# A change to a kernel

A Trainium2 kernel in Tile for eight cores. Each change is traced through the code before it is run; then its result is given, and at the end why.

## The inputs

From the reference program:

~~~python
kernel_name = 'mk_macaron_d1_jaxref_r8_6a0c5b'
~~~

The reference program's inputs, by name, type and shape, before any split over the cores:

~~~text
L0_attn_x: bfloat16 [8, 512, 128]
L0_attn_Wq: bfloat16 [128, 128]
L0_attn_bq: bfloat16 [128]
L0_attn_Wk: bfloat16 [128, 128]
L0_attn_bk: bfloat16 [128]
L0_attn_Wv: bfloat16 [128, 128]
L0_attn_bv: bfloat16 [128]
L0_attn_Wo: bfloat16 [128, 128]
L0_attn_bo: bfloat16 [128]
L0_ffn_Wg: bfloat16 [128, 8]
L0_ffn_W1: bfloat16 [8, 128, 512]
L0_ffn_b1: bfloat16 [8, 512]
L0_ffn_W2: bfloat16 [8, 512, 128]
L0_ffn_b2: bfloat16 [8, 128]
L0_ffn_Ws1: bfloat16 [128, 512]
L0_ffn_bs1: bfloat16 [512]
L0_ffn_Ws2: bfloat16 [512, 128]
L0_ffn_bs2: bfloat16 [128]
~~~

## The kernel

This version passes the check below.

~~~python
import numpy as np
import concourse.bass as bass
import concourse.tile as tile
from concourse import mybir
from concourse.masks import make_identity
AF = mybir.ActivationFunctionType
OP = mybir.AluOpType
F32 = mybir.dt.float32
BF = mybir.dt.bfloat16
D = 128
FF = 512
NE = 8
NT = 4
NH = 16
HD = 8
SCALE = float(1.0 / np.sqrt(HD))
def input_shard_spec():
    return {"L0_attn_x": (("core_a", "core_b", "hbm"), None, None)}
def kernel(tc, ins, outs):
    nc = tc.nc
    out = outs[0]
    x_in = ins["L0_attn_x"]
    pools = []
    def pool(name, bufs, **kw):
        cm = tc.tile_pool(name=name, bufs=bufs, **kw)
        pools.append(cm)
        return cm.__enter__()
    nc.scalar.preload_act_table_set("natural_log_exp_and_others")
    cst = pool("cst", 1)
    wk = pool("wk", 3)
    ppool = pool("pp", 1)
    psS = pool("psS", 1, space=bass.MemoryType.PSUM)
    psH = pool("psH", 2, space=bass.MemoryType.PSUM)
    psY = pool("psY", 2, space=bass.MemoryType.PSUM)
    x_sb = cst.tile([128, NT, D], BF, name="x_sb")
    nc.sync.dma_start(out=x_sb[:], in_=x_in[0].rearrange("(t p) d -> p t d", p=128))
    W1r = cst.tile([128, NE + 1, FF], BF, name="W1r")
    W2s = cst.tile([128, NE + 1, 4, D], BF, name="W2s")
    wqkvg = cst.tile([128, 400], BF, name="wqkvg")
    w1 = ins["L0_ffn_W1"]
    w2 = ins["L0_ffn_W2"]
    nc.scalar.dma_start(out=wqkvg[:, 384:392], in_=ins["L0_ffn_Wg"][:, :])
    for g in range(4):
        nc.sync.dma_start(out=W1r[:, 2 * g:2 * g + 2, :], in_=w1[2 * g:2 * g + 2].rearrange("e d f -> d e f"))
        nc.scalar.dma_start(out=W2s[:, 2 * g:2 * g + 2, :, :],
                            in_=w2[2 * g:2 * g + 2].rearrange("e (p j) d -> p e j d", j=4))
    nc.sync.dma_start(out=W1r[:, NE, :], in_=ins["L0_ffn_Ws1"][:, :])
    nc.scalar.dma_start(out=W2s[:, NE, :, :], in_=ins["L0_ffn_Ws2"].rearrange("(p j) d -> p j d", j=4))
    nc.sync.dma_start(out=wqkvg[:, 0:128], in_=ins["L0_attn_Wq"][:, :])
    nc.sync.dma_start(out=wqkvg[:, 128:256], in_=ins["L0_attn_Wk"][:, :])
    nc.sync.dma_start(out=wqkvg[:, 256:384], in_=ins["L0_attn_Wv"][:, :])
    Wo = cst.tile([128, D], BF, name="Wo")
    nc.sync.dma_start(out=Wo[:], in_=ins["L0_attn_Wo"][:, :])
    brow = cst.tile([1, NE + 1, 128, 4], BF, name="brow")
    bqkv = cst.tile([1, 384], BF, name="bqkv")
    b2p = cst.tile([128, D], BF, name="b2p")
    bo_bc = cst.tile([128, D], BF, name="bo_bc")
    nc.gpsimd.dma_start(out=brow[:, 0:NE], in_=ins["L0_ffn_b1"].rearrange("(o e) (p j) -> o e p j", o=1, j=4))
    nc.gpsimd.dma_start(out=brow[:, NE], in_=ins["L0_ffn_bs1"].rearrange("(o p j) -> o p j", o=1, j=4))
    nc.gpsimd.memset(b2p[:], 0.0)
    nc.gpsimd.dma_start(out=bqkv[:, 0:128], in_=ins["L0_attn_bq"].rearrange("(o d) -> o d", o=1))
    nc.gpsimd.dma_start(out=bqkv[:, 128:256], in_=ins["L0_attn_bk"].rearrange("(o d) -> o d", o=1))
    nc.gpsimd.dma_start(out=bqkv[:, 256:384], in_=ins["L0_attn_bv"].rearrange("(o d) -> o d", o=1))
    nc.gpsimd.dma_start(out=b2p[0:NE, :], in_=ins["L0_ffn_b2"][:, :])
    nc.gpsimd.dma_start(out=b2p[NE:NE + 1, :], in_=ins["L0_ffn_bs2"].rearrange("(o d) -> o d", o=1))
    nc.gpsimd.dma_start(out=bo_bc[:], in_=ins["L0_attn_bo"].rearrange("(o d) -> o d", o=1).broadcast_to([128, D]))
    ident = cst.tile([128, 128], BF, name="ident")
    make_identity(nc, ident[:])
    cen = cst.tile([128, 128], BF, name="cen")
    nc.vector.tensor_copy(cen[:], ident[:])
    nc.vector.memset(cen[0:1, :], -1.0)
    nc.vector.memset(cen[0:1, 0:1], 0.0)
    eps = cst.tile([128, 1], F32, name="eps")
    nc.vector.memset(eps[:], 1e-5)
    xn = [[cst.tile([128, D], BF, name=f"xn{s}_{i}") for i in range(NT)] for s in range(3)]
    ct = [[cst.tile([128, D], BF, name=f"ct{s}_{i}") for i in range(NT)] for s in range(2)]
    for s in range(3):
        for i in range(NT):
            nc.gpsimd.memset(xn[s][i][:, 0:1], 1.0)
    for s in range(2):
        for i in range(NT):
            nc.gpsimd.memset(ct[s][i][:], 0.0)
            nc.gpsimd.memset(ct[s][i][:, NE:NE + 1], 1.0)
    vaug = [cst.tile([128, NH, HD + 1], BF, name=f"va{i}") for i in range(NT)]
    for i in range(NT):
        nc.gpsimd.memset(vaug[i][:, :, HD:HD + 1], 1.0)
    W1p = cst.tile([128, NE + 1, 4, 128], BF, name="W1p")
    wc = cst.tile([128, 392], BF, name="wc")
    for k, e in enumerate(list(range(NE + 1))):
        ps = psH.tile([128, 512], F32, name="h")
        nc.tensor.matmul(ps[:], lhsT=cen[:], rhs=W1r[:, e, :], start=True, stop=True)
        nc.scalar.copy(out=W1p[:, e, :, :], in_=ps[:].rearrange("q (p j) -> q j p", j=4))
        nc.gpsimd.tensor_copy(W1p[0:1, e, :, :], brow[:, e].rearrange("o p j -> o j p"))
    ps = psH.tile([128, 512], F32, name="h")
    nc.tensor.matmul(ps[:, 0:392], lhsT=cen[:], rhs=wqkvg[:, 0:392], start=True, stop=True)
    nc.scalar.copy(out=wc[:], in_=ps[:, 0:392])
    nc.gpsimd.tensor_copy(wc[0:1, 0:384], bqkv[:])
    wqm = cst.tile([128, 4, 4, 4, HD], BF, name="wqm")
    nc.gpsimd.memset(wqm[:], 0.0)
    for m in range(4):
        nc.gpsimd.tensor_copy(wqm[:, m, :, m, :], wc[:, 0:128].rearrange("p (j m d) -> p j m d", j=4, m=4)[:, :, m, :])
    def layernorm_T(xt, s, i):
        st = wk.tile([128, 6], F32, name="st")
        nc.vector.bn_stats(out=st[:], in_=xt)
        mv = wk.tile([128, 2], F32, name="mv")
        nc.vector.bn_aggr(out=mv[:], in_=st[:])
        rs = wk.tile([128, 1], F32, name="rs")
        nc.scalar.activation(rs[:], mv[:, 1:2], AF.Ln, bias=eps[:], scale=1.0)
        nc.scalar.activation(rs[:], rs[:], AF.Exp, scale=-0.5)
        n = xn[s][i]
        nc.vector.tensor_scalar(out=n[:, 1:D], in0=xt[:, 1:D], scalar1=mv[:, 0:1], scalar2=rs[:],
                                op0=OP.subtract, op1=OP.mult)
        tp = psY.tile([128, 128], BF, name="tp")
        nc.tensor.transpose(tp[:], n[:], ident[:])
        xT = wk.tile([128, 128], BF, name=f"xT{s}", bufs=4)
        nc.vector.tensor_copy(xT[:], tp[:])
        return xT
    def ffn(xT, xt, s, i, acc_out, act_set, bg):
        lg = psY.tile([128, 128], F32, name="tp")
        nc.tensor.matmul(lg[:, 0:NE], lhsT=xT[:], rhs=wc[:, 384:392], start=True, stop=True)
        mx = wk.tile([128, 8], F32, name="mx")
        nc.vector.max(out=mx[:], in_=lg[:, 0:NE])
        nm = wk.tile([128, 1], F32, name="nm")
        nc.vector.tensor_scalar_mul(nm[:], mx[:, 0:1], -1.0)
        ex = wk.tile([128, NE], F32, name="ex")
        nc.scalar.activation(ex[:], lg[:, 0:NE], AF.Exp, bias=nm[:])
        ce = wk.tile([128, NE], F32, name="ce")
        den = wk.tile([128, 1], F32, name="den")
        nc.vector.scalar_tensor_tensor(out=ce[:], in0=lg[:, 0:NE], scalar=mx[:, 1:2], in1=ex[:],
                                       op0=OP.is_ge, op1=OP.mult, accum_out=den[:])
        rd = wk.tile([128, 1], F32, name="rd")
        nc.vector.reciprocal(rd[:], den[:])
        ch = wk.tile([128, NE], F32, name="ch")
        nc.vector.tensor_scalar(out=ch[:], in0=ce[:], scalar1=rd[:], scalar2=0.5, op0=OP.mult, op1=OP.mult)
        cti = ct[s][i]
        nc.vector.tensor_scalar(out=cti[:, 0:NE], in0=ce[:], scalar1=rd[:], scalar2=None, op0=OP.mult)
        tp = psY.tile([128, 128], BF, name="tp")
        nc.tensor.transpose(tp[:], cti[:], ident[:])
        ctT = wk.tile([128, 128], BF, name="ctT")
        nc.vector.tensor_copy(ctT[:], tp[:])
        acc = xt
        for k in range(NE + 1):
            for f in bg.get(k, ()):
                f()
            h = psH.tile([128, 4, 128], F32, name="h")
            for j in range(4):
                nc.tensor.matmul(h[:, j, :], lhsT=W1p[:, k, j, :], rhs=xT[:], start=True, stop=True)
            hs = wk.tile([128, 4, 128], BF, name="hs")
            if k in act_set:
                nc.scalar.activation(hs[:], h[:], AF.Relu)
            else:
                nc.vector.tensor_scalar_max(hs[:], h[:], 0.0)
            y = psY.tile([128, 128], F32, name="tp")
            for j in range(4):
                nc.tensor.matmul(y[:], lhsT=hs[:, j, :], rhs=W2s[:, k, j, :], start=(j == 0),
                                 stop=(j == 3 and k < NE))
            if k == NE:
                nc.tensor.matmul(y[:], lhsT=ctT[:], rhs=b2p[:], start=False, stop=True)
                a2 = acc_out
                sc = 0.5
            else:
                a2t = wk.tile([128, 128], F32, name="acc")
                a2 = a2t[:]
                sc = ch[:, k:k + 1]
            nc.vector.scalar_tensor_tensor(out=a2, in0=y[:], scalar=sc, in1=acc, op0=OP.mult, op1=OP.add)
            acc = a2
    KT = [None] * NT
    QM = [None] * NT
    def qkv(xT, i):
        q = psH.tile([128, 4, 128], F32, name="h")
        for m in range(4):
            nc.tensor.matmul(q[:, m, :], lhsT=wqm[:, m].rearrange("p j m d -> p (j m d)"), rhs=xT[:], start=True, stop=True)
        qs = cst.tile([128, 4, 128], BF, name=f"qs{i}")
        nc.vector.tensor_copy(qs[:], q[:])
        kv = psH.tile([128, 4, 128], F32, name="h")
        nc.tensor.matmul(kv[:, 0, :], lhsT=wc[:, 128:256], rhs=xT[:], start=True, stop=True)
        nc.tensor.matmul(kv[:, 1, :], lhsT=xT[:], rhs=wc[:, 256:384], start=True, stop=True)
        ks = cst.tile([128, 128], BF, name=f"ks{i}")
        nc.vector.tensor_copy(ks[:], kv[:, 0, :])
        nc.vector.tensor_copy(vaug[i][:, :, 0:HD], kv[:, 1, :].rearrange("p (h d) -> p h d", d=HD))
        QM[i] = qs
        KT[i] = ks
    PT = {}
    def unit(ki, qi):
        S = psS.tile([128, 4, 4, 128], F32, name="S")
        for j in range(4):
            nc.tensor.matmul(S[:, j], lhsT=KT[ki][32 * j:32 * j + 32, :], rhs=QM[qi][32 * j:32 * j + 32, :, :],
                             start=True, stop=True)
        P = ppool.tile([128, 4, 4, 128], BF, name=f"P{ki}{qi}")
        for u in range(2):
            nc.scalar.activation(P[:, 2 * u:2 * u + 2], S[:, 2 * u:2 * u + 2], AF.Exp, scale=SCALE)
        PT[ki, qi] = P
    def av(qi):
        cxt = psY.tile([128, NH, HD + 1], F32, name="tp")
        cx = cxt[:]
        for ki in range(NT):
            P = PT[ki, qi]
            for h in range(NH):
                nc.tensor.matmul(cx[:, h, :], lhsT=P[:, h // 4, h % 4, :], rhs=vaug[ki][:, h, :],
                                 start=(ki == 0 and h == 0), stop=(ki == NT - 1), skip_group_check=True)
        return cx
    def attn_out(cx, x1b, qi):
        r = wk.tile([128, NH], F32, name="r")
        nc.vector.reciprocal(r[:], cx[:, :, HD])
        cn = wk.tile([128, NH, HD], BF, name="cn")
        nc.vector.tensor_tensor(out=cn[:], in0=cx[:, :, 0:HD], in1=r[:].unsqueeze(2).broadcast_to([128, NH, HD]), op=OP.mult)
        tp = psY.tile([128, 128], BF, name="tp")
        nc.tensor.transpose(tp[:], cn[:].rearrange("p h d -> p (h d)"), ident[:])
        cT = wk.tile([128, 128], BF, name="cT")
        nc.vector.tensor_copy(cT[:], tp[:])
        o = psY.tile([128, 128], F32, name="tp")
        nc.tensor.matmul(o[:], lhsT=cT[:], rhs=Wo[:], start=True, stop=True)
        x2 = cst.tile([128, 128], F32, name=f"x2_{qi}")
        nc.vector.tensor_tensor(out=x2[:], in0=o[:], in1=x1b, op=OP.add)
        return x2
    x1 = []
    x1b = []
    x2s = {}
    fin = cst.tile([128, NT, D], BF, name="fin")
    def stage1(i, act, bg):
        xT = layernorm_T(x_sb[:, i, :], 0, i)
        x1t = cst.tile([128, 128], F32, name=f"x1_{i}")
        ffn(xT, x_sb[:, i, :], 0, i, x1t[:], act, bg)
        xb = cst.tile([128, 128], F32, name=f"x1b_{i}")
        nc.gpsimd.tensor_tensor(out=xb[:], in0=x1t[:], in1=bo_bc[:], op=OP.add)
        x1.append(x1t)
        x1b.append(xb)
        xT = layernorm_T(x1t[:], 1, i)
        qkv(xT, i)
    def stage3(i, act, bg):
        x2 = x2s[i]
        xT = layernorm_T(x2[:], 2, i)
        ffn(xT, x2[:], 1, i, fin[:, i, :], act, bg)
    def U(k, q):
        return lambda: unit(k, q)
    def A(q):
        def go():
            x2s[q] = attn_out(av(q), x1b[q][:], q)
        return go
    stage1(0, [0, 2, 4, 6, 8], {})
    stage1(1, [0, 2, 4, 6, 8], {2: [U(0, 0)]})
    stage1(2, [1, 4, 7], {1: [U(1, 0)], 3: [U(0, 1)], 6: [U(1, 1)]})
    stage1(3, [3, 6], {1: [U(2, 0)], 2: [U(2, 1)], 4: [U(0, 2)], 6: [U(1, 2)], 8: [U(2, 2)]})
    U(3, 0)()
    A(0)()
    U(3, 1)()
    stage3(0, [3, 6], {1: [U(3, 2)], 2: [A(1)], 4: [U(0, 3)], 6: [U(1, 3)], 7: [A(2)], 8: [U(2, 3)]})
    stage3(1, [1, 4, 7], {1: [U(3, 3)], 4: [A(3)]})
    stage3(2, [0, 2, 4, 6, 8], {})
    stage3(3, [0, 2, 4, 6, 8], {})
    every = cst.tile([128, 8, NT * D], BF, name="every")
    with tc.collective(replica_groups=[list(range(8))], shared_outs=[every[:]], sems=1) as cc:
        (recv,) = cc.sems
        cc.remote_dma_broadcast_einops(every[:], fin[:].rearrange("p t d -> p (t d)"), remote_sem=recv, repeat="R p f -> S p R f")
        cc.wait_inc(recv, 16, acquire=[every[:]])
    nc.sync.dma_start(out=out.rearrange("r (t p) d -> p r t d", p=128), in_=every[:].rearrange("p r (t d) -> p r t d", t=NT))
    for cm in reversed(pools):
        cm.__exit__(None, None, None)
~~~

## The check

Each version is built for the chip and then run in the instruction-level simulator with its race detector on. The run must end, and the outputs must be finite and agree with the reference within bounds. A version can fail by a data race, a semaphore race, a deadlock, NaN or inf, wrong values, a read of memory that it has not written, or a refusal by the build. The simulator fills memory that was never written with NaN and refuses most reads of bytes that still belong to an earlier tile. Tile gives a tile its slot at its first write; tiles of one tag take their slots in the order in which the code first writes them, while other ready work may be reordered; a deadlock over slots is found when the kernel is built. The race detector takes semaphore waits and drains, with what follows from them, as order. Queue order serves between TensorE's matmuls and transposes, except in the row-tile case below; on another engine it does not order a compute instruction's write after an earlier compute instruction's read, whatever the distance. It also counts as data races, when nothing orders them, two engines on one PSUM bank and 32-partition quadrant, reads included; two matmuls from different row tiles of one tiling mode into one bank and quadrant; and two Pool instructions in which different Q7 cores both read or both write the same 16 partitions, the cores being counted from each operand's start partition. A wait on an engine's compute instruction covers its earlier compute instructions. Most reads of SBUF or PSUM bytes last written under another tensor's name are refused, padding included.

## Change 1, to the kernel above

~~~diff
--- before.py
+++ after.py
@@ -8,12 +8,124 @@
 F32 = mybir.dt.float32
 BF = mybir.dt.bfloat16
 D = 128
+D1 = D - 1
 FF = 512
 NE = 8
 NT = 4
 NH = 16
 HD = 8
 SCALE = float(1.0 / np.sqrt(HD))
+class Task:
+    __slots__ = ("name", "engs", "deps", "emit", "banks", "free", "prio", "nd", "succ", "ready", "end", "eng", "where", "idx", "low")
+    def __init__(self, name, engs, deps, emit, banks=None, free=(), low=0.0):
+        self.name, self.engs, self.deps, self.emit = name, engs, deps, emit
+        self.banks, self.free, self.low = banks, free, low
+class Planner:
+    HOP = 200.0
+    def __init__(self):
+        self.tasks = {}
+        self.fixed = {}
+    def arrive(self, name, t):
+        self.fixed[name] = t
+    def add(self, name, engs, deps, emit, **kw):
+        assert name not in self.tasks, name
+        t = Task(name, engs, list(deps), emit, **kw)
+        t.idx = len(self.tasks)
+        self.tasks[name] = t
+    def plan(self, start):
+        T = self.tasks
+        for t in T.values():
+            t.succ, t.nd, t.ready, t.end = [], 0, 0.0, None
+        for t in T.values():
+            for d in t.deps:
+                if d in self.fixed:
+                    t.ready = max(t.ready, self.fixed[d])
+                else:
+                    T[d].succ.append(t)
+                    t.nd += 1
+        order = []
+        indeg = {n: t.nd for n, t in T.items()}
+        q = [t for t in T.values() if t.nd == 0]
+        while q:
+            t = q.pop()
+            order.append(t)
+            for u in t.succ:
+                indeg[u.name] -= 1
+                if indeg[u.name] == 0:
+                    q.append(u)
+        assert len(order) == len(T), [n for n in T if indeg[n]]
+        for t in reversed(order):
+            t.prio = min(t.engs.values()) + max([u.prio + self.HOP for u in t.succ], default=0.0)
+        free_at = dict(start)
+        bank_free = [0.0] * 8
+        holders = {}
+        avail = [t for t in T.values() if t.nd == 0]
+        out = []
+        now = 0.0
+        done = 0
+        while done < len(T):
+            best = None
+            for e in free_at:
+                if free_at[e] > now:
+                    continue
+                cand = None
+                for t in avail:
+                    if e not in t.engs or self.rdy(t, e) > now:
+                        continue
+                    key = (-(t.prio - t.low), t.idx)
+                    if cand is not None and key > cand[0]:
+                        continue
+                    w = self.place(t, bank_free, now) if t.banks else ()
+                    if w is None:
+                        continue
+                    cand = (key, t, w)
+                if cand is not None:
+                    best = (e, cand[1], cand[2])
+                    break
+            if best is None:
+                nxt = [v for v in free_at.values() if v > now]
+                nxt += [r for t in avail for e in t.engs for r in (self.rdy(t, e),) if r > now]
+                nxt += [b for b in bank_free if now < b < 1e17]
+                assert nxt, ("stuck", now, [t.name for t in avail])
+                now = min(nxt)
+                continue
+            e, t, w = best
+            avail.remove(t)
+            t.eng, t.where = e, w
+            t.end = now + t.engs[e]
+            free_at[e] = t.end
+            out.append((now, len(out), t, e, w))
+            for b in w:
+                bank_free[b] = 1e18
+            if w:
+                holders[t.name] = w
+            for f in t.free:
+                nm, part = f if isinstance(f, tuple) else (f, None)
+                for b in (holders[nm] if part is None else holders[nm][2 * part:2 * part + 2]):
+                    bank_free[b] = t.end + self.HOP
+            done += 1
+            for u in t.succ:
+                u.nd -= 1
+                if u.nd == 0:
+                    avail.append(u)
+        self.makespan = max(t.end for t in T.values())
+        return out
+    def rdy(self, t, e):
+        r = t.ready
+        for d in t.deps:
+            if d in self.fixed:
+                continue
+            p = self.tasks[d]
+            r = max(r, p.end + (self.HOP if p.eng != e else (0.0 if e == "PE" else 5.0)))
+        return r
+    @staticmethod
+    def place(t, bank_free, now):
+        if t.banks == "S":
+            return (0, 1, 2, 3) if all(bank_free[b] <= now for b in range(4)) else None
+        for b in ((4, 5, 6, 7, 0, 1, 2, 3) if t.banks == "any" else (4, 5, 6, 7)):
+            if bank_free[b] <= now:
+                return (b,)
+        return None
 def input_shard_spec():
     return {"L0_attn_x": (("core_a", "core_b", "hbm"), None, None)}
 def kernel(tc, ins, outs):
@@ -29,230 +141,354 @@
     cst = pool("cst", 1)
     wk = pool("wk", 3)
     ppool = pool("pp", 1)
-    psS = pool("psS", 1, space=bass.MemoryType.PSUM)
-    psH = pool("psH", 2, space=bass.MemoryType.PSUM)
-    psY = pool("psY", 2, space=bass.MemoryType.PSUM)
+    psum = pool("psum", 1, space=bass.MemoryType.PSUM)
     x_sb = cst.tile([128, NT, D], BF, name="x_sb")
-    nc.sync.dma_start(out=x_sb[:], in_=x_in[0].rearrange("(t p) d -> p t d", p=128))
     W1r = cst.tile([128, NE + 1, FF], BF, name="W1r")
+    W1p = cst.tile([128, NE + 1, FF], BF, name="W1p")
     W2s = cst.tile([128, NE + 1, 4, D], BF, name="W2s")
-    wqkvg = cst.tile([128, 400], BF, name="wqkvg")
+    wr = cst.tile([128, 400], BF, name="wr")
+    wc = cst.tile([128, 392], BF, name="wc")
+    Wo = cst.tile([128, D], BF, name="Wo")
+    b2p = cst.tile([128, D], BF, name="b2p")
+    bo_bc = cst.tile([128, D], BF, name="bo_bc")
     w1 = ins["L0_ffn_W1"]
     w2 = ins["L0_ffn_W2"]
-    nc.scalar.dma_start(out=wqkvg[:, 384:392], in_=ins["L0_ffn_Wg"][:, :])
-    for g in range(4):
-        nc.sync.dma_start(out=W1r[:, 2 * g:2 * g + 2, :], in_=w1[2 * g:2 * g + 2].rearrange("e d f -> d e f"))
-        nc.scalar.dma_start(out=W2s[:, 2 * g:2 * g + 2, :, :],
-                            in_=w2[2 * g:2 * g + 2].rearrange("e (p j) d -> p e j d", j=4))
-    nc.sync.dma_start(out=W1r[:, NE, :], in_=ins["L0_ffn_Ws1"][:, :])
+    def ld2(eng, lo, hi):
+        eng.dma_start(out=W2s[:, lo:hi, :, :], in_=w2[lo:hi].rearrange("e (p j) d -> p e j d", j=4))
+    nc.sync.dma_start(out=x_sb[:], in_=x_in[0].rearrange("(p t) d -> p t d", t=NT))
+    nc.scalar.dma_start(out=W1r[:, NE, :], in_=ins["L0_ffn_Ws1"][:, :])
+    nc.sync.dma_start(out=wr[:, 384:392], in_=ins["L0_ffn_Wg"][:, :])
+    nc.scalar.dma_start(out=W1r[:, 0:2, :], in_=w1[0:2].rearrange("e d f -> d e f"))
+    nc.sync.dma_start(out=W1p[D1:D, 0:NE, :], in_=ins["L0_ffn_b1"].rearrange("(o e) f -> o e f", o=1))
+    nc.sync.dma_start(out=W1p[D1:D, NE, :], in_=ins["L0_ffn_bs1"].rearrange("(o f) -> o f", o=1))
     nc.scalar.dma_start(out=W2s[:, NE, :, :], in_=ins["L0_ffn_Ws2"].rearrange("(p j) d -> p j d", j=4))
-    nc.sync.dma_start(out=wqkvg[:, 0:128], in_=ins["L0_attn_Wq"][:, :])
-    nc.sync.dma_start(out=wqkvg[:, 128:256], in_=ins["L0_attn_Wk"][:, :])
-    nc.sync.dma_start(out=wqkvg[:, 256:384], in_=ins["L0_attn_Wv"][:, :])
-    Wo = cst.tile([128, D], BF, name="Wo")
-    nc.sync.dma_start(out=Wo[:], in_=ins["L0_attn_Wo"][:, :])
-    brow = cst.tile([1, NE + 1, 128, 4], BF, name="brow")
-    bqkv = cst.tile([1, 384], BF, name="bqkv")
-    b2p = cst.tile([128, D], BF, name="b2p")
-    bo_bc = cst.tile([128, D], BF, name="bo_bc")
-    nc.gpsimd.dma_start(out=brow[:, 0:NE], in_=ins["L0_ffn_b1"].rearrange("(o e) (p j) -> o e p j", o=1, j=4))
-    nc.gpsimd.dma_start(out=brow[:, NE], in_=ins["L0_ffn_bs1"].rearrange("(o p j) -> o p j", o=1, j=4))
-    nc.gpsimd.memset(b2p[:], 0.0)
-    nc.gpsimd.dma_start(out=bqkv[:, 0:128], in_=ins["L0_attn_bq"].rearrange("(o d) -> o d", o=1))
-    nc.gpsimd.dma_start(out=bqkv[:, 128:256], in_=ins["L0_attn_bk"].rearrange("(o d) -> o d", o=1))
-    nc.gpsimd.dma_start(out=bqkv[:, 256:384], in_=ins["L0_attn_bv"].rearrange("(o d) -> o d", o=1))
-    nc.gpsimd.dma_start(out=b2p[0:NE, :], in_=ins["L0_ffn_b2"][:, :])
-    nc.gpsimd.dma_start(out=b2p[NE:NE + 1, :], in_=ins["L0_ffn_bs2"].rearrange("(o d) -> o d", o=1))
-    nc.gpsimd.dma_start(out=bo_bc[:], in_=ins["L0_attn_bo"].rearrange("(o d) -> o d", o=1).broadcast_to([128, D]))
+    nc.sync.dma_start(out=W1r[:, 2:4, :], in_=w1[2:4].rearrange("e d f -> d e f"))
+    ld2(nc.sync, 0, 2)
+    nc.sync.dma_start(out=W1r[:, 4:6, :], in_=w1[4:6].rearrange("e d f -> d e f"))
+    ld2(nc.sync, 2, 4)
+    nc.sync.dma_start(out=W1r[:, 6:8, :], in_=w1[6:8].rearrange("e d f -> d e f"))
+    ld2(nc.sync, 4, 6)
+    ld2(nc.sync, 6, 8)
     ident = cst.tile([128, 128], BF, name="ident")
     make_identity(nc, ident[:])
     cen = cst.tile([128, 128], BF, name="cen")
-    nc.vector.tensor_copy(cen[:], ident[:])
-    nc.vector.memset(cen[0:1, :], -1.0)
-    nc.vector.memset(cen[0:1, 0:1], 0.0)
+    nc.gpsimd.memset(cen[:], 0.0)
+    nc.gpsimd.affine_select(out=cen[:], in_=cen[:], compare_op=OP.not_equal, fill=-1.0, base=-(D - 1), pattern=[[0, 128]],
+                            channel_multiplier=1)
+    nc.gpsimd.tensor_tensor(out=cen[:], in0=cen[:], in1=ident[:], op=OP.add)
     eps = cst.tile([128, 1], F32, name="eps")
-    nc.vector.memset(eps[:], 1e-5)
     xn = [[cst.tile([128, D], BF, name=f"xn{s}_{i}") for i in range(NT)] for s in range(3)]
     ct = [[cst.tile([128, D], BF, name=f"ct{s}_{i}") for i in range(NT)] for s in range(2)]
+    vaug = [cst.tile([128, NH, HD + 1], BF, name=f"va{i}") for i in range(NT)]
+    wqm = cst.tile([128, 4, 4, 4, HD], BF, name="wqm")
+    nc.vector.memset(eps[:], 1e-5)
+    nc.vector.memset(wc[:, 384:392], 0.0)
     for s in range(3):
         for i in range(NT):
-            nc.gpsimd.memset(xn[s][i][:, 0:1], 1.0)
+            nc.vector.memset(xn[s][i][:, D1:D], 1.0)
+    nc.vector.memset(b2p[:], 0.0)
     for s in range(2):
         for i in range(NT):
-            nc.gpsimd.memset(ct[s][i][:], 0.0)
-            nc.gpsimd.memset(ct[s][i][:, NE:NE + 1], 1.0)
-    vaug = [cst.tile([128, NH, HD + 1], BF, name=f"va{i}") for i in range(NT)]
+            nc.vector.memset(ct[s][i][:], 0.0)
+            nc.vector.memset(ct[s][i][:, NE:NE + 1], 1.0)
+    nc.vector.memset(wqm[:], 0.0)
     for i in range(NT):
-        nc.gpsimd.memset(vaug[i][:, :, HD:HD + 1], 1.0)
-    W1p = cst.tile([128, NE + 1, 4, 128], BF, name="W1p")
-    wc = cst.tile([128, 392], BF, name="wc")
-    for k, e in enumerate(list(range(NE + 1))):
-        ps = psH.tile([128, 512], F32, name="h")
-        nc.tensor.matmul(ps[:], lhsT=cen[:], rhs=W1r[:, e, :], start=True, stop=True)
-        nc.scalar.copy(out=W1p[:, e, :, :], in_=ps[:].rearrange("q (p j) -> q j p", j=4))
-        nc.gpsimd.tensor_copy(W1p[0:1, e, :, :], brow[:, e].rearrange("o p j -> o j p"))
-    ps = psH.tile([128, 512], F32, name="h")
-    nc.tensor.matmul(ps[:, 0:392], lhsT=cen[:], rhs=wqkvg[:, 0:392], start=True, stop=True)
-    nc.scalar.copy(out=wc[:], in_=ps[:, 0:392])
-    nc.gpsimd.tensor_copy(wc[0:1, 0:384], bqkv[:])
-    wqm = cst.tile([128, 4, 4, 4, HD], BF, name="wqm")
-    nc.gpsimd.memset(wqm[:], 0.0)
-    for m in range(4):
-        nc.gpsimd.tensor_copy(wqm[:, m, :, m, :], wc[:, 0:128].rearrange("p (j m d) -> p j m d", j=4, m=4)[:, :, m, :])
-    def layernorm_T(xt, s, i):
-        st = wk.tile([128, 6], F32, name="st")
-        nc.vector.bn_stats(out=st[:], in_=xt)
-        mv = wk.tile([128, 2], F32, name="mv")
-        nc.vector.bn_aggr(out=mv[:], in_=st[:])
-        rs = wk.tile([128, 1], F32, name="rs")
-        nc.scalar.activation(rs[:], mv[:, 1:2], AF.Ln, bias=eps[:], scale=1.0)
-        nc.scalar.activation(rs[:], rs[:], AF.Exp, scale=-0.5)
-        n = xn[s][i]
-        nc.vector.tensor_scalar(out=n[:, 1:D], in0=xt[:, 1:D], scalar1=mv[:, 0:1], scalar2=rs[:],
-                                op0=OP.subtract, op1=OP.mult)
-        tp = psY.tile([128, 128], BF, name="tp")
-        nc.tensor.transpose(tp[:], n[:], ident[:])
-        xT = wk.tile([128, 128], BF, name=f"xT{s}", bufs=4)
-        nc.vector.tensor_copy(xT[:], tp[:])
-        return xT
-    def ffn(xT, xt, s, i, acc_out, act_set, bg):
-        lg = psY.tile([128, 128], F32, name="tp")
-        nc.tensor.matmul(lg[:, 0:NE], lhsT=xT[:], rhs=wc[:, 384:392], start=True, stop=True)
-        mx = wk.tile([128, 8], F32, name="mx")
-        nc.vector.max(out=mx[:], in_=lg[:, 0:NE])
-        nm = wk.tile([128, 1], F32, name="nm")
-        nc.vector.tensor_scalar_mul(nm[:], mx[:, 0:1], -1.0)
-        ex = wk.tile([128, NE], F32, name="ex")
-        nc.scalar.activation(ex[:], lg[:, 0:NE], AF.Exp, bias=nm[:])
-        ce = wk.tile([128, NE], F32, name="ce")
-        den = wk.tile([128, 1], F32, name="den")
-        nc.vector.scalar_tensor_tensor(out=ce[:], in0=lg[:, 0:NE], scalar=mx[:, 1:2], in1=ex[:],
-                                       op0=OP.is_ge, op1=OP.mult, accum_out=den[:])
-        rd = wk.tile([128, 1], F32, name="rd")
-        nc.vector.reciprocal(rd[:], den[:])
-        ch = wk.tile([128, NE], F32, name="ch")
-        nc.vector.tensor_scalar(out=ch[:], in0=ce[:], scalar1=rd[:], scalar2=0.5, op0=OP.mult, op1=OP.mult)
-        cti = ct[s][i]
-        nc.vector.tensor_scalar(out=cti[:, 0:NE], in0=ce[:], scalar1=rd[:], scalar2=None, op0=OP.mult)
-        tp = psY.tile([128, 128], BF, name="tp")
-        nc.tensor.transpose(tp[:], cti[:], ident[:])
-        ctT = wk.tile([128, 128], BF, name="ctT")
-        nc.vector.tensor_copy(ctT[:], tp[:])
-        acc = xt
-        for k in range(NE + 1):
-            for f in bg.get(k, ()):
-                f()
-            h = psH.tile([128, 4, 128], F32, name="h")
+        nc.vector.memset(vaug[i][:, :, HD:HD + 1], 1.0)
+    nc.gpsimd.dma_start(out=b2p[0:NE, :], in_=ins["L0_ffn_b2"][:, :])
+    nc.gpsimd.dma_start(out=b2p[NE:NE + 1, :], in_=ins["L0_ffn_bs2"].rearrange("(o d) -> o d", o=1))
+    for n, nm in enumerate(("q", "k", "v")):
+        nc.gpsimd.dma_start(out=wc[D1:D, 128 * n:128 * n + 128], in_=ins["L0_attn_b" + nm].rearrange("(o d) -> o d", o=1))
+    for n, nm in enumerate(("q", "k", "v")):
+        nc.sync.dma_start(out=wr[:, 128 * n:128 * n + 128], in_=ins["L0_attn_W" + nm][:, :])
+    nc.sync.dma_start(out=Wo[:], in_=ins["L0_attn_Wo"][:, :])
+    nc.sync.dma_start(out=bo_bc[:], in_=ins["L0_attn_bo"].rearrange("(o d) -> o d", o=1).broadcast_to([128, D]))
+    pl = Planner()
+    pl.arrive("x", 2470)
+    pl.arrive("Wg", 3000)
+    pl.arrive("W1r8", 3070)
+    for e in range(NE):
+        pl.arrive(f"W1r{e}", (4000, 5200, 6700, 8100)[e // 2])
+        pl.arrive(f"W2_{e}", (6000, 7400, 8800, 9500)[e // 2])
+    pl.arrive("W2_8", 4500)
+    pl.arrive("qkv", 10500)
+    pl.arrive("b2", 6000)
+    V = {}
+    cnt = [0]
+    vec, act_, pool_ = nc.vector, nc.scalar, nc.gpsimd
+    def ps(where, shape, dt=F32):
+        cnt[0] += 1
+        return psum.tile(shape, dt, name=f"ps{cnt[0]}", offset=2048 * where[0])
+    def mk(name, shape, dt=F32, **kw):
+        V[name] = wk.tile(shape, dt, name=name.split("/")[0], **kw)
+        return V[name]
+    def ev(e, o, i_):
+        if e == "ACT":
+            act_.copy(out=o, in_=i_)
+        else:
+            vec.tensor_copy(o, i_)
+    def mm(o, l, r, start=True, stop=True, **kw):
+        nc.tensor.matmul(o, lhsT=l, rhs=r, start=start, stop=stop, **kw)
+    def t_wp(e):
+        def p(eng, w):
+            V[f"wps{e}"] = ps(w, [128, FF])
+            mm(V[f"wps{e}"][:], cen[:], W1r[:, e, :])
+        def v(eng, w):
+            ev(eng, W1p[0:D1, e, :], V[f"wps{e}"][0:D1, :])
+        pl.add(f"wp{e}", {"PE": 430}, [f"W1r{e}"], p, banks="any")
+        pl.add(f"wpe{e}", {"ACT": 478, "DVE": 598}, [f"wp{e}"], v, free=(f"wp{e}",))
+    def t_wpg():
+        def p(eng, w):
+            V["wg"] = ps(w, [128, 512])
+            mm(V["wg"][:, 0:NE], cen[:], wr[:, 384:392])
+        pl.add("wpg", {"PE": 50}, ["Wg"], p, banks="any")
+        pl.add("wpge", {"DVE": 75}, ["wpg"], lambda eng, w: ev(eng, wc[0:D1, 384:392], V["wg"][0:D1, 0:NE]), free=("wpg",))
+    def t_wpq():
+        def p(eng, w):
+            V["wq"] = ps(w, [128, 512])
+            mm(V["wq"][:, 0:384], cen[:], wr[:, 0:384])
+        def c(eng, w):
+            for m in range(4):
+                pool_.tensor_copy(wqm[:, m, :, m, :],
+                                  wc[:, 0:128].rearrange("p (j m d) -> p j m d", j=4, m=4)[:, :, m, :])
+        pl.add("wpq", {"PE": 200}, ["qkv"], p, banks="any")
+        pl.add("wpqe", {"ACT": 370, "DVE": 470}, ["wpq"], lambda eng, w: ev(eng, wc[0:D1, 0:384], V["wq"][0:D1, 0:384]),
+               free=("wpq",))
+        pl.add("wqm", {"POOL": 600}, ["wpqe"], c)
+    def t_ln(s, i, xname, xget, bank):
+        n = f"{s}_{i}"
+        def b(eng, w):
+            st = mk("st/" + n, [128, 6])
+            mv = mk("mv/" + n, [128, 2])
+            vec.bn_stats(out=st[:], in_=xget())
+            vec.bn_aggr(out=mv[:], in_=st[:])
+        def r(eng, w):
+            rs = mk("rs/" + n, [128, 1])
+            act_.activation(rs[:], V["mv/" + n][:, 1:2], AF.Ln, bias=eps[:], scale=1.0)
+            act_.activation(rs[:], rs[:], AF.Exp, scale=-0.5)
+        def x(eng, w):
+            vec.tensor_scalar(out=xn[s][i][:, 0:D1], in0=xget()[:, 0:D1], scalar1=V["mv/" + n][:, 0:1],
+                              scalar2=V["rs/" + n][:], op0=OP.subtract, op1=OP.mult)
+        def p(eng, w):
+            V["lt/" + n] = ps(w, [128, 1024], BF)
+            nc.tensor.transpose(V["lt/" + n][:, 0:128], xn[s][i][:], ident[:])
+        def c(eng, w):
+            V["xT" + n] = cst.tile([128, 128], BF, name=f"xT{n}")
+            ev(eng, V["xT" + n][:], V["lt/" + n][:, 0:128])
+        pl.add("bn" + n, {"DVE": 280}, [xname], b)
+        pl.add("rs" + n, {"ACT": 430}, ["bn" + n], r)
+        pl.add("xn" + n, {"DVE": 223}, ["rs" + n], x)
+        pl.add("lt" + n, {"PE": 66}, ["xn" + n], p, banks=bank)
+        pl.add("xT" + n, {"DVE": 131, "ACT": 158}, ["lt" + n], c, free=("lt" + n,))
+    def t_gate(s, i, bank):
+        n = f"{s}_{i}"
+        def p(eng, w):
+            V["lg/" + n] = ps(w, [128, 512])
+            mm(V["lg/" + n][:, 0:NE], V["xT" + n][:], wc[:, 384:392])
+        def g1(eng, w):
+            mx = mk("mx/" + n, [128, 8])
+            nm = mk("nm/" + n, [128, 1])
+            vec.max(out=mx[:], in_=V["lg/" + n][:, 0:NE])
+            vec.tensor_scalar_mul(nm[:], mx[:, 0:1], -1.0)
+        def g2(eng, w):
+            ex = mk("ex/" + n, [128, NE])
+            act_.activation(ex[:], V["lg/" + n][:, 0:NE], AF.Exp, bias=V["nm/" + n][:])
+        def g3(eng, w):
+            ce = mk("ce/" + n, [128, NE])
+            dn = mk("dn/" + n, [128, 1])
+            rd = mk("rd/" + n, [128, 1])
+            vec.scalar_tensor_tensor(out=ce[:], in0=V["lg/" + n][:, 0:NE], scalar=V["mx/" + n][:, 1:2], in1=V["ex/" + n][:],
+                                     op0=OP.is_ge, op1=OP.mult, accum_out=dn[:])
+            vec.reciprocal(rd[:], dn[:])
+            mk("xs/" + n, [128, NE, D], BF)
+        def sc(q):
+            def f(eng, w):
+                en = vec if eng == "DVE" else pool_
+                for e in (2 * q, 2 * q + 1):
+                    en.tensor_scalar(out=V["xs/" + n][:, e, :], in0=xn[s][i][:], scalar1=V["ce/" + n][:, e:e + 1],
+                                     scalar2=V["rd/" + n][:], op0=OP.mult, op1=OP.mult)
+            return f
+        def tr(h):
+            def f(eng, w):
+                V[f"xst{h}/" + n] = ps(w, [128, 8, 128], BF)
+                for a in range(4):
+                    nc.tensor.transpose(V[f"xst{h}/" + n][:, a, :], V["xs/" + n][:, 4 * h + a, :], ident[:])
+            return f
+        def te(h):
+            def f(eng, w):
+                t = mk(f"xTe{h}/" + n, [128, 4, D], BF)
+                ev(eng, t[:], V[f"xst{h}/" + n][:, 0:4, :])
+            return f
+        def cc(eng, w):
+            pool_.tensor_scalar(out=ct[s // 2][i][:, 0:NE], in0=V["ce/" + n][:], scalar1=V["rd/" + n][:], scalar2=1.0,
+                                op0=OP.mult, op1=OP.mult)
+        def cp(eng, w):
+            V["ctt/" + n] = ps(w, [128, 1024], BF)
+            nc.tensor.transpose(V["ctt/" + n][:, 0:128], ct[s // 2][i][:], ident[:])
+        def ce_(eng, w):
+            t = mk("ctT/" + n, [128, 128], BF)
+            ev(eng, t[:], V["ctt/" + n][:, 0:128])
+        pl.add("lg" + n, {"PE": 50}, ["xT" + n, "wpge"], p, banks=bank)
+        pl.add("ga" + n, {"DVE": 145}, ["lg" + n], g1)
+        pl.add("gb" + n, {"ACT": 151}, ["ga" + n], g2)
+        pl.add("gc" + n, {"DVE": 215}, ["gb" + n], g3, free=("lg" + n,))
+        for q in range(4):
+            pl.add(f"xs{q}_{n}", {"DVE": 330, "POOL": 680}, ["gc" + n], sc(q))
+        for h in range(2):
+            pl.add(f"xt{h}_{n}", {"PE": 264}, [f"xs{2 * h}_{n}", f"xs{2 * h + 1}_{n}"], tr(h), banks=bank)
+            pl.add(f"xe{h}_{n}", {"DVE": 332, "ACT": 478}, [f"xt{h}_{n}"], te(h), free=(f"xt{h}_{n}",))
+        pl.add("ct" + n, {"POOL": 130}, ["gc" + n], cc)
+        pl.add("cp" + n, {"PE": 66}, ["ct" + n], cp, banks=bank)
+        pl.add("ce" + n, {"DVE": 131, "ACT": 158}, ["cp" + n], ce_, free=("cp" + n,))
+    fin = cst.tile([128, NT, D], BF, name="fin")
+    def w1v(k, j):
+        return W1p[:, k, :].rearrange("q (p j) -> q j p", j=4)[:, j, :]
+    def t_ffn(s, i, bank, gate_on):
+        n = f"{s}_{i}"
+        ks = [NE] + list(range(NE))
+        prev = None
+        for o, k in enumerate(ks):
+            def hp(eng, w, k=k):
+                h = ps(w, [128, 4, 128])
+                V[f"h{k}/" + n] = h
+                rhs = V["xT" + n][:] if k == NE else V[f"xTe{k // 4}/" + n][:, k % 4, :]
+                for j in range(4):
+                    mm(h[:, j, :], w1v(k, j), rhs)
+            def re(eng, w, k=k):
+                hs = wk.tile([128, 4, 128], BF, name="hs", bufs=16)
+                V[f"hs{k}/" + n] = hs
+                if eng == "ACT":
+                    act_.activation(hs[:], V[f"h{k}/" + n][:], AF.Relu)
+                else:
+                    vec.tensor_scalar_max(hs[:], V[f"h{k}/" + n][:], 0.0)
+            def yp(eng, w, k=k, o=o):
+                if o == 0:
+                    V["y/" + n] = ps(w, [128, 512])
+                y = V["y/" + n][:, 0:128]
+                hs = V[f"hs{k}/" + n]
+                for j in range(4):
+                    mm(y, hs[:, j, :], W2s[:, k, j, :], start=(o == 0 and j == 0), stop=False)
+                if o == NE:
+                    mm(y, V["ctT/" + n][:], b2p[:], start=False, stop=True)
+            src = "xT" + n if k == NE else f"xe{k // 4}_{n}"
+            gd = [gate_on] if (o == 0 and gate_on) else []
+            pl.add(f"h{k}_{n}", {"PE": 268}, [src, f"wpe{k}"] + gd, hp, banks=bank)
+            pl.add(f"r{k}_{n}", {"ACT": 478, "DVE": 598}, [f"h{k}_{n}"], re, free=(f"h{k}_{n}",))
+            d = [f"r{k}_{n}", f"W2_{k}"] + ([prev] if prev else []) + (["ce" + n, "b2"] if o == NE else [])
+            pl.add(f"y{k}_{n}", {"PE": 268 if o < NE else 335}, d, yp, **({"banks": bank} if o == 0 else {}))
+            prev = f"y{k}_{n}"
+        def fi(eng, w):
+            y = V["y/" + n][:, 0:128]
+            if s == 0:
+                t = cst.tile([128, 128], F32, name=f"x1_{i}")
+                V[f"x1_{i}"] = t
+                vec.scalar_tensor_tensor(out=t[:], in0=y, scalar=0.5, in1=x_sb[:, i, :], op0=OP.mult, op1=OP.add)
+            else:
+                vec.scalar_tensor_tensor(out=fin[:, i, :], in0=y, scalar=0.5, in1=V[f"x2_{i}"][:], op0=OP.mult, op1=OP.add)
+        pl.add("fin" + n, {"DVE": 200}, [prev], fi, free=(f"y{NE}_{n}",))
+    def t_qkv(i, bank):
+        n = f"1_{i}"
+        def xb(eng, w):
+            t = cst.tile([128, 128], F32, name=f"x1b_{i}")
+            V[f"x1b_{i}"] = t
+            pool_.tensor_tensor(out=t[:], in0=V[f"x1_{i}"][:], in1=bo_bc[:], op=OP.add)
+        def qp(eng, w):
+            V[f"qp{i}"] = ps(w, [128, 4, 128])
+            for m in range(4):
+                mm(V[f"qp{i}"][:, m, :], wqm[:, m].rearrange("p j m d -> p (j m d)"), V["xT" + n][:])
+        def qe(eng, w):
+            V[f"qs{i}"] = cst.tile([128, 4, 128], BF, name=f"qs{i}")
+            ev(eng, V[f"qs{i}"][:], V[f"qp{i}"][:])
+        def kp(eng, w):
+            V[f"kp{i}"] = ps(w, [128, 4, 128])
+            mm(V[f"kp{i}"][:, 0, :], wc[:, 128:256], V["xT" + n][:])
+            mm(V[f"kp{i}"][:, 1, :], V["xT" + n][:], wc[:, 256:384])
+        def ke(eng, w):
+            V[f"ks{i}"] = cst.tile([128, 128], BF, name=f"ks{i}")
+            ev(eng, V[f"ks{i}"][:], V[f"kp{i}"][:, 0, :])
+        def ve(eng, w):
+            ev(eng, vaug[i][:, :, 0:HD], V[f"kp{i}"][:, 1, :].rearrange("p (h d) -> p h d", d=HD))
+        pl.add(f"x1b{i}", {"POOL": 250}, [f"fin0_{i}"], xb)
+        pl.add(f"qp{i}", {"PE": 268}, ["xT" + n, "wqm"], qp, banks=bank)
+        pl.add(f"qe{i}", {"ACT": 478, "DVE": 598}, [f"qp{i}"], qe, free=(f"qp{i}",))
+        pl.add(f"kp{i}", {"PE": 134}, ["xT" + n, "wqm"], kp, banks=bank)
+        pl.add(f"ke{i}", {"ACT": 158, "DVE": 200}, [f"kp{i}"], ke)
+        pl.add(f"ve{i}", {"ACT": 158, "DVE": 200}, [f"kp{i}", f"ke{i}"], ve, free=(f"kp{i}",))
+    def t_unit(ki, qi):
+        n = f"{ki}{qi}"
+        def sp(eng, w):
+            S = [ps((2 * u,), [128, 2, 4, 128]) for u in range(2)]
+            V["S" + n] = S
             for j in range(4):
-                nc.tensor.matmul(h[:, j, :], lhsT=W1p[:, k, j, :], rhs=xT[:], start=True, stop=True)
-            hs = wk.tile([128, 4, 128], BF, name="hs")
-            if k in act_set:
-                nc.scalar.activation(hs[:], h[:], AF.Relu)
-            else:
-                nc.vector.tensor_scalar_max(hs[:], h[:], 0.0)
-            y = psY.tile([128, 128], F32, name="tp")
-            for j in range(4):
-                nc.tensor.matmul(y[:], lhsT=hs[:, j, :], rhs=W2s[:, k, j, :], start=(j == 0),
-                                 stop=(j == 3 and k < NE))
-            if k == NE:
-                nc.tensor.matmul(y[:], lhsT=ctT[:], rhs=b2p[:], start=False, stop=True)
-                a2 = acc_out
-                sc = 0.5
-            else:
-                a2t = wk.tile([128, 128], F32, name="acc")
-                a2 = a2t[:]
-                sc = ch[:, k:k + 1]
-            nc.vector.scalar_tensor_tensor(out=a2, in0=y[:], scalar=sc, in1=acc, op0=OP.mult, op1=OP.add)
-            acc = a2
-    KT = [None] * NT
-    QM = [None] * NT
-    def qkv(xT, i):
-        q = psH.tile([128, 4, 128], F32, name="h")
-        for m in range(4):
-            nc.tensor.matmul(q[:, m, :], lhsT=wqm[:, m].rearrange("p j m d -> p (j m d)"), rhs=xT[:], start=True, stop=True)
-        qs = cst.tile([128, 4, 128], BF, name=f"qs{i}")
-        nc.vector.tensor_copy(qs[:], q[:])
-        kv = psH.tile([128, 4, 128], F32, name="h")
-        nc.tensor.matmul(kv[:, 0, :], lhsT=wc[:, 128:256], rhs=xT[:], start=True, stop=True)
-        nc.tensor.matmul(kv[:, 1, :], lhsT=xT[:], rhs=wc[:, 256:384], start=True, stop=True)
-        ks = cst.tile([128, 128], BF, name=f"ks{i}")
-        nc.vector.tensor_copy(ks[:], kv[:, 0, :])
-        nc.vector.tensor_copy(vaug[i][:, :, 0:HD], kv[:, 1, :].rearrange("p (h d) -> p h d", d=HD))
-        QM[i] = qs
-        KT[i] = ks
-    PT = {}
-    def unit(ki, qi):
-        S = psS.tile([128, 4, 4, 128], F32, name="S")
-        for j in range(4):
-            nc.tensor.matmul(S[:, j], lhsT=KT[ki][32 * j:32 * j + 32, :], rhs=QM[qi][32 * j:32 * j + 32, :, :],
-                             start=True, stop=True)
-        P = ppool.tile([128, 4, 4, 128], BF, name=f"P{ki}{qi}")
+                mm(S[j // 2][:, j % 2], V[f"ks{ki}"][32 * j:32 * j + 32, :], V[f"qs{qi}"][32 * j:32 * j + 32, :, :])
+            V["P" + n] = ppool.tile([128, 4, 4, 128], BF, name="P" + n)
+        pl.add("S" + n, {"PE": 500}, sorted({f"ke{ki}", f"qe{qi}"}), sp, banks="S")
         for u in range(2):
-            nc.scalar.activation(P[:, 2 * u:2 * u + 2], S[:, 2 * u:2 * u + 2], AF.Exp, scale=SCALE)
-        PT[ki, qi] = P
-    def av(qi):
-        cxt = psY.tile([128, NH, HD + 1], F32, name="tp")
-        cx = cxt[:]
-        for ki in range(NT):
-            P = PT[ki, qi]
-            for h in range(NH):
-                nc.tensor.matmul(cx[:, h, :], lhsT=P[:, h // 4, h % 4, :], rhs=vaug[ki][:, h, :],
-                                 start=(ki == 0 and h == 0), stop=(ki == NT - 1), skip_group_check=True)
-        return cx
-    def attn_out(cx, x1b, qi):
-        r = wk.tile([128, NH], F32, name="r")
-        nc.vector.reciprocal(r[:], cx[:, :, HD])
-        cn = wk.tile([128, NH, HD], BF, name="cn")
-        nc.vector.tensor_tensor(out=cn[:], in0=cx[:, :, 0:HD], in1=r[:].unsqueeze(2).broadcast_to([128, NH, HD]), op=OP.mult)
-        tp = psY.tile([128, 128], BF, name="tp")
-        nc.tensor.transpose(tp[:], cn[:].rearrange("p h d -> p (h d)"), ident[:])
-        cT = wk.tile([128, 128], BF, name="cT")
-        nc.vector.tensor_copy(cT[:], tp[:])
-        o = psY.tile([128, 128], F32, name="tp")
-        nc.tensor.matmul(o[:], lhsT=cT[:], rhs=Wo[:], start=True, stop=True)
-        x2 = cst.tile([128, 128], F32, name=f"x2_{qi}")
-        nc.vector.tensor_tensor(out=x2[:], in0=o[:], in1=x1b, op=OP.add)
-        return x2
-    x1 = []
-    x1b = []
-    x2s = {}
-    fin = cst.tile([128, NT, D], BF, name="fin")
-    def stage1(i, act, bg):
-        xT = layernorm_T(x_sb[:, i, :], 0, i)
-        x1t = cst.tile([128, 128], F32, name=f"x1_{i}")
-        ffn(xT, x_sb[:, i, :], 0, i, x1t[:], act, bg)
-        xb = cst.tile([128, 128], F32, name=f"x1b_{i}")
-        nc.gpsimd.tensor_tensor(out=xb[:], in0=x1t[:], in1=bo_bc[:], op=OP.add)
-        x1.append(x1t)
-        x1b.append(xb)
-        xT = layernorm_T(x1t[:], 1, i)
-        qkv(xT, i)
-    def stage3(i, act, bg):
-        x2 = x2s[i]
-        xT = layernorm_T(x2[:], 2, i)
-        ffn(xT, x2[:], 1, i, fin[:, i, :], act, bg)
-    def U(k, q):
-        return lambda: unit(k, q)
-    def A(q):
-        def go():
-            x2s[q] = attn_out(av(q), x1b[q][:], q)
-        return go
-    stage1(0, [0, 2, 4, 6, 8], {})
-    stage1(1, [0, 2, 4, 6, 8], {2: [U(0, 0)]})
-    stage1(2, [1, 4, 7], {1: [U(1, 0)], 3: [U(0, 1)], 6: [U(1, 1)]})
-    stage1(3, [3, 6], {1: [U(2, 0)], 2: [U(2, 1)], 4: [U(0, 2)], 6: [U(1, 2)], 8: [U(2, 2)]})
-    U(3, 0)()
-    A(0)()
-    U(3, 1)()
-    stage3(0, [3, 6], {1: [U(3, 2)], 2: [A(1)], 4: [U(0, 3)], 6: [U(1, 3)], 7: [A(2)], 8: [U(2, 3)]})
-    stage3(1, [1, 4, 7], {1: [U(3, 3)], 4: [A(3)]})
-    stage3(2, [0, 2, 4, 6, 8], {})
-    stage3(3, [0, 2, 4, 6, 8], {})
+            def ex(eng, w, u=u):
+                act_.activation(V["P" + n][:, 2 * u:2 * u + 2], V["S" + n][u][:], AF.Exp, scale=SCALE)
+            pl.add(f"E{u}_{n}", {"ACT": 904}, ["S" + n], ex, free=(("S" + n, u),))
+    def t_av(qi, bank):
+        def ap(eng, w):
+            cx = ps(w, [128, 512])[:, 0:NH * (HD + 1)].rearrange("p (h d) -> p h d", d=HD + 1)
+            V[f"cx{qi}"] = cx
+            for ki in range(NT):
+                P = V[f"P{ki}{qi}"]
+                for h in range(NH):
+                    mm(cx[:, h, :], P[:, h // 4, h % 4, :], vaug[ki][:, h, :], start=(ki == 0 and h == 0),
+                       stop=(ki == NT - 1), skip_group_check=True)
+        def nr(eng, w):
+            cx = V[f"cx{qi}"]
+            r = mk(f"r/{qi}", [128, NH])
+            vec.reciprocal(r[:], cx[:, :, HD])
+            cn = mk(f"cn/{qi}", [128, NH, HD], BF)
+            vec.tensor_tensor(out=cn[:], in0=cx[:, :, 0:HD], in1=r[:].unsqueeze(2).broadcast_to([128, NH, HD]), op=OP.mult)
+        def tp(eng, w):
+            V[f"wt{qi}"] = ps(w, [128, 1024], BF)
+            nc.tensor.transpose(V[f"wt{qi}"][:, 0:128], V[f"cn/{qi}"][:].rearrange("p h d -> p (h d)"), ident[:])
+        def te(eng, w):
+            ev(eng, mk(f"cT/{qi}", [128, 128], BF)[:], V[f"wt{qi}"][:, 0:128])
+        def op(eng, w):
+            V[f"wo{qi}"] = ps(w, [128, 512])
+            mm(V[f"wo{qi}"][:, 0:128], V[f"cT/{qi}"][:], Wo[:])
+        def oe(eng, w):
+            V[f"x2_{qi}"] = cst.tile([128, 128], F32, name=f"x2_{qi}")
+            vec.tensor_tensor(out=V[f"x2_{qi}"][:], in0=V[f"wo{qi}"][:, 0:128], in1=V[f"x1b_{qi}"][:], op=OP.add)
+        pl.add(f"av{qi}", {"PE": 1760}, [f"E{u}_{k}{qi}" for k in range(NT) for u in range(2)] + [f"ve{k}" for k in range(NT)],
+               ap, banks=bank)
+        pl.add(f"nr{qi}", {"DVE": 300}, [f"av{qi}"], nr, free=(f"av{qi}",))
+        pl.add(f"wt{qi}", {"PE": 66}, [f"nr{qi}"], tp, banks=bank)
+        pl.add(f"we{qi}", {"DVE": 131, "ACT": 158}, [f"wt{qi}"], te, free=(f"wt{qi}",))
+        pl.add(f"wo{qi}", {"PE": 66}, [f"we{qi}"], op, banks=bank)
+        pl.add(f"x2{qi}", {"DVE": 200}, [f"wo{qi}", f"x1b{qi}"], oe, free=(f"wo{qi}",))
+    t_wpg()
+    for e in [NE] + list(range(NE)):
+        t_wp(e)
+    t_wpq()
+    for i in range(NT):
+        bk = "any" if i < 2 else "low"
+        t_ln(0, i, "x", lambda i=i: x_sb[:, i, :], bk)
+        t_gate(0, i, bk)
+        t_ffn(0, i, bk, None if i < 2 else f"y{NE - 1}_0_{i - 2}")
+        t_ln(1, i, f"fin0_{i}", lambda i=i: V[f"x1_{i}"][:], "low")
+        t_qkv(i, "low")
+    for a in range(NT):
+        for ki, qi in [(a, b) for b in range(a)] + [(b, a) for b in range(a)] + [(a, a)]:
+            t_unit(ki, qi)
+    for i in range(NT):
+        bk = "any" if i >= 2 else "low"
+        t_av(i, "low")
+        t_ln(2, i, f"x2{i}", lambda i=i: V[f"x2_{i}"][:], "low")
+        t_gate(2, i, bk)
+        t_ffn(2, i, bk, None if i < 2 else f"y{NE - 1}_2_{i - 2}")
+    plan = pl.plan({"PE": 2600.0, "ACT": 1500.0, "DVE": 500.0, "POOL": 5500.0})
+    with tc.manual_schedule(engines={mybir.EngineType.PE, mybir.EngineType.Activation, mybir.EngineType.DVE,
+                                     mybir.EngineType.Pool}):
+        for _, _, t, e, w in plan:
+            t.emit(e, w)
     every = cst.tile([128, 8, NT * D], BF, name="every")
     with tc.collective(replica_groups=[list(range(8))], shared_outs=[every[:]], sems=1) as cc:
         (recv,) = cc.sems
         cc.remote_dma_broadcast_einops(every[:], fin[:].rearrange("p t d -> p (t d)"), remote_sem=recv, repeat="R p f -> S p R f")
         cc.wait_inc(recv, 16, acquire=[every[:]])
-    nc.sync.dma_start(out=out.rearrange("r (t p) d -> p r t d", p=128), in_=every[:].rearrange("p r (t d) -> p r t d", t=NT))
+    nc.sync.dma_start(out=out.rearrange("r (p t) d -> p r t d", t=NT), in_=every[:].rearrange("p r (t d) -> p r t d", t=NT))
     for cm in reversed(pools):
         cm.__exit__(None, None, None)
~~~

### Trace

1. Hunks in diff order.
 - `Task`/`Planner`: a build-time list scheduler over the engines PE, ACT, DVE and POOL. It models engine time and eight PSUM banks.
 - Pools: three PSUM pools become one `psum` with `offset=2048 * where[0]`. `wk = pool("wk", 3)` is unchanged.
 - Loads: tokens are viewed as `(p t)`. Biases go by DMA into row 127 of `W1p` and `wc`. `brow` and `bqkv` are gone.
 - Constants: `cen` now uses row 127, and the ones column of `xn` moves to column 127.
 - Compute: tasks replace the functions. The gate scales `xn` into `xs`, and one `y` accumulates all nine experts.
 - Emission: inside `tc.manual_schedule` on the four engines, in plan order.
 - Output: viewed as `(p t)`.

2. Is the centring still right? `affine_select` tests p - 127: rows 0 to 126 keep 0, row 127 becomes -1. Adding `ident` gives 1 on the diagonal and -1 along row 127, with [127,127] = 0. So product row m is W[m] - W[127], and evictions write `0:D1` only. The normalized row sums to zero, so dropping column 127 is exact. Row 127 holds biases for `W1p` and for `wc[:, 0:384]`. For the gate it holds the zero from `nc.vector.memset(wc[:, 384:392], 0.0)`. Every row has a writer.

3. Does the token order survive? Load and store use the same `(p t)` split, and the printed attention has no mask, so permuting keys and queries together is harmless.

4. Does scaling before the ReLU alter the FFN? `xs` = xn * ce * rd, its ones column included, so the hidden input is g(Wx + b) with g >= 0, and relu gives g times the old value. Column j of `"q (p j) -> q j p"` is hidden unit 4p + j, as in `W2s`. `y` opens with `start=(o == 0 and j == 0)` and ends with `ctT` x `b2p`, where `ct` carries the gates and a 1 at index 8. `fi` multiplies by 0.5 and adds x. The algebra agrees.

5. PSUM. S uses two tiles at banks 0 and 2, each two banks wide. Matmul j writes bank j, so the four row tiles land in four different banks. `y` holds its bank until `free=(f"y{NE}_{n}",)`, where NE is the shared expert, the task that took the bank. The Trainium skill's PSUM page says a `first_mm` clears its whole bank over the quadrants written; no other group opens inside a held `y` bank. How the builder orders tiles with overlapping explicit offsets is not printed.

6. SBUF space: `W1r`, `W1p` and `W2s` take 9,216 B each, the P tiles 65,536, `hs` 16,384, `every` 8,192. That is far under 208 KiB.

7. SBUF slots: does the plan respect `wk`'s three buffers? `mk` does `wk.tile(shape, dt, name=name.split("/")[0], **kw)`, so every `mv/0_i` has the name `mv`. Names act as tags here: in the passing version, `lg`, `tp`, `y`, `cxt` and `o` all take name "tp", and only then do 4 + 2 + 2 banks fit. So `mv` has three slots. `place` checks PSUM banks only, and no line of `Planner` counts SBUF slots.

8. Run the plan on DVE. DVE is free at 500. The only DVE tasks with no unplanned dependency are `bn0_0` to `bn0_3`, all ready at 2470 (`pl.arrive("x", 2470)`). Blocks 0 and 1 have the longer chains, because `h8_0_2` and `h8_0_3` wait for `y7_0_0` and `y7_0_1`. Thus `bn0_0` takes 2470 to 2750 and `bn0_1` takes 2750 to 3030.

9. ACT: `rs0_0` is ready at 2750 + 200 = 2950 and ends at 3380. `xn0_0` on DVE is therefore ready only at 3580.

10. DVE at 3030: `wpg` starts on PE at 3000 and ends at 3050, so `wpge` is ready at 3250, not yet. `wpe8` is later: `wp8` runs 3070 to 3500, ready at 3700. So a third `bn` runs, 3030 to 3310. At 3310 the candidates are `wpge` and the last `bn`. If `wpge` goes first it ends at 3385, and then only the last `bn` is ready, starting 3385 and ending 3665. If the last `bn` goes first it starts at 3310. Either way all four `bn` tasks precede `xn0_0`, whose ready time is 3580. Another order among the four `bn` tasks would give the same count: the first `xn` is still ready at 3580.

11. Consequence in slots. Emission order on DVE is four times `bn_stats` and `bn_aggr`, and then `xn0_0`. The first three `bn_aggr` writes take slots 0, 1 and 2 of `mv`. The fourth needs a slot back. `mv/0_0` is read by `rs0_0` on ACT, and also by `scalar1=V["mv/" + n][:, 0:1]` in `xn0_0`, on DVE and behind the fourth `bn_aggr`. The same holds for the other two. No slot can come free before the instruction that waits for one.

12. Could reordering rescue it? In the passing version the scheduler may move other ready work ahead. Here the emission stands in `with tc.manual_schedule(engines={... DVE ...})`, naming DVE. The body of that call is not printed, but its purpose can only be to keep the written order on the named engines. Then the fourth `bn_aggr` blocks DVE and `xn0_0` never issues.

13. Is `st` the same? No: each `st` is read last by the `bn_aggr` directly after it, so its slots return. Other three-slot tags such as `xs`, `ce` and `rd` have no guard in the planner either, but are met later.

14. Weighing. The algebra, banks and space hold as far as printed. The `mv` cycle follows from constants in the plan, independent of runtime timing, and comes among the very first DVE instructions. Forecast: the build finds a deadlock over the `mv` slots. The remaining doubt is whether manual scheduling lets `xn0_0` pass the blocked `bn_aggr`.

Verdict before the run: it deadlocks (chance of passing: 8 in 100).

### Result

The version deadlocked.

~~~text
concourse.bass_interp.DeadlockException: Deadlock detected!
Tile mv_240 (needed by I-242, InstBNStatsAggregate from kernel.py::263) is waiting for a slot of tag 'mv' (without tag= or offset=, a tile's tag is its name) of pool 'wk' (bufs=3); all of that tag's slots are held by mv_217, mv_221, mv_230.
If the tiles on a line above must be live at the same time, raise bufs= for their tag or give some of them another tag.
Core 0, ins I-243, InstTensorScalarPtr from kernel.py::269 deadlocked waiting for instruction I-242, InstBNStatsAggregate from kernel.py::263 to start in instruction I-243
Core 0, ins I-247, InstTensorScalarPtr from kernel.py::269 deadlocked waiting for instruction I-243, InstTensorScalarPtr from kernel.py::269 to start in instruction I-247
Core 0, ins I-252, InstMatmult from kernel.py::273 deadlocked waiting for instruction I-243, InstTensorScalarPtr from kernel.py::269 to complete in instruction I-252
Core 0, ins I-254, InstMatmult from kernel.py::273 deadlocked waiting for instruction I-247, InstTensorScalarPtr from kernel.py::269 to complete in instruction I-254
Core 0, ins I-254, InstMatmult from kernel.py::273 deadlocked waiting for instruction I-252, InstMatmult from kernel.py::273 to start in instruction I-254
Core 0, ins I-256, InstMatmult from kernel.py::230 deadlocked waiting for instruction I-254, InstMatmult from kernel.py::273 to start in instruction I-256
Core 0, ins I-257, InstTensorCopy from kernel.py::228 deadlocked waiting for instruction I-247, InstTensorScalarPtr from kernel.py::269 to start in instruction I-257
Core 0, ins I-259, InstTensorCopy from kernel.py::226 deadlocked waiting for instruction I-252, InstMatmult from kernel.py::273 to complete in instruction I-259
Core 0, ins I-261, InstTensorCopy from kernel.py::226 deadlocked waiting for instruction I-254, InstMatmult from kernel.py::273 to complete in instruction I-261
Core 0, ins I-261, InstTensorCopy from kernel.py::226 deadlocked waiting for 
~~~

## Trying a fix

Step 11 found this: `mv_240`, written by I-242, lacks a slot while `mv_217`, `mv_221` and `mv_230` await readers such as I-243, queued behind it. Four slots cover one live tile per block. `hs` likewise needs 36: experts 0 to 7 of blocks 2 and 3 can precede `y7_0_0`.

~~~diff
--- before.py
+++ after.py
@@ -140,5 +140,5 @@
     nc.scalar.preload_act_table_set("natural_log_exp_and_others")
     cst = pool("cst", 1)
-    wk = pool("wk", 3)
+    wk = pool("wk", 4)
     ppool = pool("pp", 1)
     psum = pool("psum", 1, space=bass.MemoryType.PSUM)
@@ -355,5 +355,5 @@
                     mm(h[:, j, :], w1v(k, j), rhs)
             def re(eng, w, k=k):
-                hs = wk.tile([128, 4, 128], BF, name="hs", bufs=16)
+                hs = wk.tile([128, 4, 128], BF, name="hs", bufs=36)
                 V[f"hs{k}/" + n] = hs
                 if eng == "ACT":
~~~

Each `mk` tag has one live tile per block: a block's next write descends from its last reads, so four slots suffice. Stage 0 writes 36 `hs` tiles, and stage 2 starts after all their reads. SBUF comes to roughly 184,000 B, below about 212,800. PSUM banks follow the plan's frees. A race or a wrong value never reached before is the remaining risk, so passing is likely but not sure. Chance of passing: 77 in 100.

The patched version passed the check.

The patched version passed, so four slots are enough for this plan, and no second fault shows; it was not run on a chip. The patch cures the fault and gives up only SBUF, 20,480 B of it for `hs`. "`hs` likewise needs 36" is false as a need: 36 is all that stage 0 writes, an upper bound, and no run tested that hunk alone. `Planner` still counts no SBUF slots.

## Why change 1 failed

The rule comes from the message and the code: a tile without `tag=` or `offset=` takes its name as tag, and a write that needs a slot of a full tag must not stand, in a kept engine order, before the reader that gives that slot back.

Before the change, `layernorm_T` wrote its `mv` and the `tensor_scalar` that reads it last before the next call wrote another, so three slots were enough.

On a chip. The build stops while the instructions are being ordered, so no program exists and nothing reaches a chip.

The trace in hindsight. The forecast was right. Steps 7 to 11 decided it, and their numbers hold. Step 12 rested on a guess about the unprinted body of `manual_schedule`; the message settles that the fourth `bn_aggr` is not passed. It also settles that names act as tags and that `st` is not the tag named. Step 13's concern about `xs`, `ce` and `rd` never showed in the failing version, which stopped earlier. The patched version gives each of them four slots, enough because a block's next tile of a tag is written only after the last reads of its previous one.

To carry over. When a change fixes the instruction order by a hand-made plan, count for each shared tag, at each write of a new tile, how many earlier tiles of that tag still have a reader behind that write on the same engine, and compare that with `bufs`; where a live tile's last reader stands on another engine, see whether it waits, directly or through other instructions, for the write that needs the slot. A planner that tracks only PSUM banks leaves SBUF slots unchecked.
